# A change to a kernel

A Trainium2 kernel in raw Bass. Each change is traced through the code before it is run; then its result is given, and at the end why.

## The inputs

The reference program's inputs, by name, type and shape:

~~~text
x: float32 [6250, 128]
src: int32 [206250]
dst: int32 [206250]
edge_attr_16: float32 [206250, 16]
edge_attr_16_n2: float32 [206250, 16]
L0_gnn_weight: float32 [128, 128]
L0_gnn_bias: float32 [128]
L1_gnn_Wq: float32 [128, 64]
L1_gnn_Wang_k: float32 [128, 16]
L1_gnn_Wlin_k: float32 [128, 64]
L1_gnn_W1k: float32 [16, 64]
L1_gnn_b1k: float32 [64]
L1_gnn_W2k: float32 [64, 64]
L1_gnn_Wang_v: float32 [128, 16]
L1_gnn_Wlin_v: float32 [128, 128]
L1_gnn_W1v: float32 [16, 64]
L1_gnn_b1v: float32 [64]
L1_gnn_W2v: float32 [64, 128]
L1_gnn_Wdot: float32 [8, 8]
L1_gnn_Wout: float32 [128, 128]
~~~

## The kernel

This version passes the check below. Parts that the changes do not touch are left out, as marked.

~~~python
from contextlib import ExitStack
import numpy as np
import concourse.bass as bass
from concourse import mybir
F32 = mybir.dt.float32
BF16 = mybir.dt.bfloat16
F16 = mybir.dt.float16
I32 = mybir.dt.int32
F8 = mybir.dt.float8e4
FR = mybir.dt.float32r
U8 = mybir.dt.uint8
U16 = mybir.dt.uint16
# ... lines 13 to 15 left out
P = 128
D = 128
DQ = 64
H = 8
EA = 16
HID = 64
GT = 4
GE = GT * P
# ... lines 24 to 27 left out
ROW = D + 2 * H
EXACT = 63
SLOTS = 64
HI = 32
WT = 8
WE = WT * P
PER = 16
MARK = 2.0 ** -11
# ... lines 36 to 41 stand in the diff
    with eng.If(held == value):
        body()
def semaphores(nc, ctx):
    held = {}
    def sem(name):
        if name not in held:
            held[name] = ctx.enter_context(nc.semaphore(name))
        return held[name]
    return sem
def clear_spent(eng, spent):
    nums = sorted(spent)
# ... lines 53 to 68 left out
def program(nc, a, out):
    N = a["n_nodes"]
    NB = a["x"].shape[0] // P
    NP = NB * P
    TILES = a["src_cols"].shape[1]
    G = TILES // GT
    TRASH = NP * NB
    halves = [(0, NB // 2), (NB // 2, NB)]
    T_bytes = nc.dram_tensor("adjacency_bytes", [NP, P * SPAN], U8, kind="Internal").ap()
    T_full = nc.dram_tensor("adjacency_full", [(TRASH + WE) * P, 1], F32, kind="Internal").ap()
    parts = {kind: nc.dram_tensor(f"parts_{kind}", [2 * EA, G * GE], F32, kind="Internal").ap()
# ... lines 80 to 87 left out
    same_row = nc.dram_tensor("same_row", [1, G * GE], F32, kind="Internal").ap()
# ... lines 89 to 94 left out
    with ExitStack() as whole:
        def keep(name, shape, dt=F32):
            return whole.enter_context(nc.sbuf_tensor(name, shape, dt))
        ident = keep("ident", [P, P])
        dinv = keep("dinv", [P, NB])
        first_edge = keep("first_edge", [P, NB], I32)
        last_edge = keep("last_edge", [P, NB], I32)
        has_edges = keep("has_edges", [P, NB])
# ... lines 103 to 105 left out
        row_next = keep("row_next", [P, NB], I32)
        dinv_s = keep("dinv_s", [P, NB])
        src_s = keep("src_s", [P, TILES], I32)
# ... lines 109 to 117 stand in the diff
                     row_first, row_next, neg_table, keep_table, NB, G)
        with nc.sbuf_tensor("feats_hops", [P, NB, D], F32) as feats:
            propagate(nc, sem, a, T_bytes, crowded, 0, parts, q_first, ident, dinv_s, x_res, feats, by_block, NB, G)
            propagate_full(nc, sem, a, as_matrix(T_full), crowded, 1, in_order["feats"], ident, dinv, x_res, feats, by_block, NB, halves)
            first_layer(nc, a, sem, spent, NB, ident, x_res, feats, dinv_s, x1_table, q_first, q_place, q_table, G)
# ... lines 123 to 129 stand in the diff
            return ctx.enter_context(nc.sbuf_tensor("c_" + name, shape, dt))
# ... lines 131 to 148 stand in the diff
            nc.tensor.matmul(over[:, 0:1], ones[:], most[:], start=True, stop=True).then_inc(joined, 1)
# ... lines 150 to 163 stand in the diff
    M = -(-NB // 2)
    BATCH = 32
    NBATCH = P // BATCH
# ... lines 167 to 169 left out
    of_pair = [[b for b in (2 * m, 2 * m + 1) if b < NB] for m in range(M)]
    def gathered(m):
        return 16 * sum(len(of_pair[u]) for u in range(m % 2, m + 1, 2))
    stores = [[2 * len(of_pair[m]), 2 * len(of_pair[m])] for m in range(M)]
# ... lines 174 to 176 left out
    with ExitStack() as ctx:
        def sb(name, shape, kind=F32):
            return ctx.enter_context(nc.sbuf_tensor("lists_" + name, shape, kind))
# ... lines 180 to 200 stand in the diff
        count = sb("count", [P, NB])
        rows = [sb(f"rows{s}", [P, 2, GE], I32) for s in range(2)]
        runs = [sb(f"runs{s}", [P, 2, SLOTS, 2], I32) for s in range(2)]
        valid = [sb(f"valid{s}", [P, 2, SLOTS]) for s in range(2)]
        code = [sb(f"code{s}", [P, 2, SLOTS]) for s in range(2)]
        ci = [sb(f"ci{s}", [P, P], I32) for s in range(2)]
# ... lines 207 to 215 stand in the diff
        deg = sb("deg", [P, NB])
        root = sb("root", [P, NB])
        aside = sb("aside", [P, NB])
# ... lines 219 to 222 left out
        turn_ps = [ctx.enter_context(nc.psum_tensor(f"lists_turn_ps{s}", [P, 512], F32)) for s in range(2)]
        table_ps = [ctx.enter_context(nc.psum_tensor(f"lists_table_ps{s}", [P, 4, P], I32)) for s in range(2)]
        word_lo = [table_ps[s][:, 0, :] for s in range(2)]
# ... lines 226 to 232 stand in the diff
        pads_clear = sem("pads_clear")
        same_set = sem("same_set")
        same_out = sem("same_out")
        dve_prep = sem("dve_prep")
        signed = sem("counted")
        row_ready = sem("row_ready")
        rows_got = [sem("landed"), sem("landed1")]
        start_ready = sem("ready")
        runs_got = [sem("runs_got0"), sem("runs_got1")]
        coded = sem("operand_set")
        turned = sem("pe_for_dve")
        decoded = sem("psum_left_by_dve")
        hit = sem("masked")
        hot = sem("onehot")
        hot_used = sem("onehot_used")
        hot_by_pool = sem("hot_by_pool")
# ... lines 249 to 251 left out
        fin = sem("fin")
        rooted = sem("rooted")
        block = ctx.enter_context(nc.Block())
# ... lines 255 to 261 stand in the diff
                sp.dma_start(same_row.rearrange("o (p t) -> (o p) t", p=P), same_f[:]).then_inc(same_out, 16)
                for g in range(2 * M):
                    m, side = divmod(g, 2)
                    sp.wait_ge(evicted, (g + 1) * (STAGE // TILE))
                    for par, b in enumerate(of_pair[m]):
                        by_node = T.rearrange("(p b) s -> p b s", b=NB)[side * STAGE:(side + 1) * STAGE, b, :].rearrange(
                            "(i odd) (h l) -> odd h i l", odd=2, h=HI)
                        for odd in range(2):
                            q = (2 * odd + par) * HI
                            sp.dma_start(by_node[odd], staged[g % 3][q:q + HI, :, :]).then_inc(stored[g % 3], 16)
                for g in range(2 * M - 3, 2 * M):
                    sp.wait_ge(stored[g % 3], written(g))
                sp.wait_ge(same_out, 16)
            where(nc, sp, flag, value, body)
# ... lines 276 to 283 stand in the diff
                        act.wait_ge(signed, n_signed[0] - 1)
                    nc.scalar.activation(signs[n_signed[0] % 2][:, 0:n], src, ACT.Sign, bias=node_half[:, b:b + 1],
                                         scale=-1.0, accum_out=into[:, b:b + 1]).then_inc(signed, 1)
                    n_signed[0] += 1
                def count_rows(m):
                    for b in of_pair[m]:
                        sign(coarse[:], G, below_row, b)
                def count_inside(m, par):
                    sign(rows[m % 2][:, par, :], GE, below, of_pair[m][par])
                def evict(t):
                    g, at = divmod(t, STAGE // TILE)
                    n, last = divmod(t + 1, BATCH // TILE)
                    if last == 0:
                        act.wait_ge(hot_used, n)
                    else:
                        act.wait_ge(tiled, n * (BATCH // TILE - 1) + last)
# ... lines 300 to 307 stand in the diff
                                   rows_ps[t % 2][:, :, 0:4 * LO].rearrange("q s (r w) -> q s r w", w=LW)).then_inc(evicted, 1)
                for m in range(-5, M):
                    for part in range(4):
# ... lines 311 to 317 stand in the diff
                                act.wait_ge(rows_got[(m + 3) % 2], gathered(m + 3))
                            count_inside(m + 3, part - 1)
                act.wait_ge(fin, 1)
                nc.scalar.activation(root[:], deg[:], ACT.Sqrt).then_inc(rooted, 1)
            where(nc, act, flag, value, body)
# ... lines 323 to 366 stand in the diff
            where(nc, pool, flag, value, body)
        @block.vector
        def _(dve):
            def body():
                done = [0]
                def chain(ins):
                    done[0] += 1
                    ins.then_inc(dve_prep, 1)
                    dve.wait_ge(dve_prep, done[0])
                def find_row(m):
                    at = slice(2 * m, 2 * m + len(of_pair[m]))
                    dve.wait_ge(signed, signed_rows[m])
                    chain(nc.vector.tensor_scalar(row_raw[:, at], below_row[:, at], 0.5, G / 2 - 1.0, ALU.mult, ALU.add))
                    chain(nc.vector.tensor_scalar(row[:, at], row_raw[:, at], 0.0, None, ALU.max))
                    nc.vector.tensor_scalar(row_i[:, at], row_raw[:, at], 0.0, None, ALU.max).then_inc(row_ready, 1)
                def find_start(m):
                    at = slice(2 * m, 2 * m + len(of_pair[m]))
                    dve.wait_ge(signed, signed_inside[m])
# ... lines 385 to 388 left out
                def list_runs(m):
                    s = m % 2
                    dve.wait_ge(runs_got[s], gathered(m))
                    for par, b in enumerate(of_pair[m]):
                        ins = nc.vector.tensor_scalar(valid[s][:, par, :], runs[s][:, par, :, 1], node[:, b:b + 1], 0.0,
                                                      ALU.is_equal, ALU.add, accum_out=count[:, b:b + 1])
                        ins.then_inc(dve_prep, 1)
                        done[0] += 1
                    if len(of_pair[m]) == 1:
                        nc.vector.memset(valid[s][:, 1, :], 0.0).then_inc(dve_prep, 1)
                        done[0] += 1
                    dve.wait_ge(dve_prep, done[0])
# ... lines 401 to 405 left out
                    nc.vector.tensor_copy(code[s][:, 0:n, SLOTS - 1],
                                          self_code[:, 2 * m:2 * m + n]).then_inc(coded, 1)
                def decode(m):
                    s = m % 2
                    dve.wait_ge(turned, m + 1)
                    if m >= 2:
                        dve.wait_ge(hot, NBATCH * (m - 1))
                        dve.wait_ge(hot_by_pool, NBATCH * (m - 1))
# ... lines 414 to 416 left out
                    nc.vector.tensor_scalar(shift_lo[s][:], ci[s][:], 3, 3, ALU.bitwise_and, ALU.logical_shift_left)
                    nc.vector.tensor_scalar(word_hi[s], ci[s][:], 4, HW - 1, ALU.logical_shift_right, ALU.bitwise_and)
# ... lines 419 to 425 stand in the diff
                def one_hots(m, j):
                    s, d, n = m % 2, j * BATCH, m * NBATCH + j
                    if j == 0:
                        dve.wait_ge(decoded, m + 1)
                    if n >= 2:
                        dve.wait_ge(hot, n - 1)
# ... lines 432 to 439 stand in the diff
                    nc.vector.tensor_tensor(hot_lo[n % 3][:], hit_lo[n % 2][:], spread(byte_lo[s], d, LW),
# ... lines 441 to 464 stand in the diff
                    for j in range(NBATCH):
                        if m >= 0:
# ... lines 467 to 474 stand in the diff
                nc.vector.tensor_copy(aside[:], aside_i[:]).then_inc(fin, 1)
                chain(nc.vector.tensor_scalar(has_edges[:], count[:], 1.0, None, ALU.is_ge))
                dve.wait_ge(fin, 1)
                chain(nc.vector.tensor_tensor(shift[:], start[:, 0:NB], aside[:], ALU.subtract))
                chain(nc.vector.tensor_tensor(shift[:], shift[:], has_edges[:], ALU.mult))
                chain(nc.vector.tensor_tensor(first_edge[:], shift[:], aside[:], ALU.add))
                chain(nc.vector.scalar_tensor_tensor(out=final[:], in0=start[:, 0:NB], scalar=-1.0, in1=count[:],
                                                     op0=ALU.add, op1=ALU.add))
                chain(nc.vector.tensor_scalar(last_edge[:], final[:], 0.0, None, ALU.max))
                dve.wait_ge(rooted, 1)
                chain(nc.vector.reciprocal(dinv[:], root[:]))
            where(nc, dve, flag, value, body)
# ... lines 487 to 493 stand in the diff
                    if m >= 2:
                        pe.wait_ge(decoded, m - 1)
                    nc.tensor.transpose(turn_ps[s][:, 0:P], code[s][:].rearrange("p two e -> p (two e)"),
                                        ident[:]).then_inc(turned, 1)
                def multiply(m, j):
                    n = m * NBATCH + j
                    pe.wait_ge(hot, n + 1)
                    pe.wait_ge(hot_by_pool, n + 1)
                    his = hot_hi[n % 3][:].rearrange("p i w -> p (i w)").bitcast(F8)
                    los = hot_lo[n % 3][:].rearrange("p i w -> p (i w)").bitcast(F8)
                    for i in range(BATCH):
# ... lines 505 to 523 left out
def build_adjacency(nc, sem, a, T_flat, dt, parts, flag, value, q_first, same_row, ident, dinv, first_edge, last_edge,
                    has_edges, NB, NP, G, TRASH):
    TILES = G * GT
# ... lines 527 to 532 left out
    T = T_flat[0:NP * NP, :].rearrange("(d s) o -> d (s o)", s=NP)
    tag = "half_" if dt == F16 else "full_"
    with ExitStack() as ctx:
        def sb(name, shape, kind=F32):
            return ctx.enter_context(nc.sbuf_tensor(tag + name, shape, kind))
# ... lines 538 to 556 left out
        ones = sb("ones", [P, P])
# ... lines 558 to 566 left out
        part = sb("part", [P, WT])
# ... lines 568 to 579 left out
        before = sb("before", [P, NB])
# ... lines 581 to 587 left out
        same_f = sb("same_f", [P, TILES])
        dst_p = sb("dst_p", [P, TILES], I32)
        old_p = sb("old_p", [P, TILES], I32)
# ... lines 591 to 595 left out
        cols_in = sem("cols_in")
        pool_const = sem("pool_const")
        pool_step = sem("pool_step")
        paused = sem("paused")
        dve_prep = sem("dve_prep")
        zeros_set = sem("zeros_set")
        cleared = sem("cleared")
        row_in = [sem("hbm_in0"), sem("hbm_in1")]
# ... lines 604 to 620 left out
        same_set = sem("same_set")
        same_out = sem("same_out")
        q_cleared = sem("q_cleared")
        block = ctx.enter_context(nc.Block())
        @block.sync
        def _(sp):
            def body():
                sp.dma_start(src_i[:], a["src_cols"]).then_inc(cols_in, 16)
                sp.dma_start(bit[:], a["bit"]).then_inc(cols_in, 16)
                sp.dma_start(per_bit[:], a["per_bit"]).then_inc(cols_in, 16)
                sp.dma_start(dst_i[:], a["dst_cols"]).then_inc(cols_in, 16)
                sp.dma_start(dst_p[:], a["dst"].rearrange("o (p t) -> (o p) t", p=P)).then_inc(cols_in, 16)
                sp.dma_start(old_p[:], a["dst_before"].rearrange("o (p t) -> (o p) t", p=P)).then_inc(cols_in, 16)
                sp.wait_ge(same_set, 1)
                sp.dma_start(same_row.rearrange("o (p t) -> (o p) t", p=P), same_f[:]).then_inc(same_out, 16)
# ... lines 636 to 638 left out
                def both_keys(edges, s):
                    sp.dma_start(keys[s][0:NBITS, :],
                                 a["src"][:, edges].to_broadcast([NBITS, WE])).then_inc(row_in[s], 16)
# ... lines 642 to 659 left out
        def _(act):
            def body():
# ... lines 662 to 674 left out
                def halve(s):
                    nc.scalar.activation(halfs[s][:], masked[:], ACT.Identity, scale=per_bit[:],
                                         bias=minus_half[:]).then_inc(halved, 1)
                act.wait_ge(masked_n, 1)
                halve(0)
                def stored(kind, row):
                    rows = parts[kind][row * EA:(row + 1) * EA, :]
                    return rows.rearrange("f e -> (f e)").rearrange("(p c) -> p c", p=P)
                STORES = [[(n, kind, part_n)] for part_n in range(2) for n, kind in enumerate(("sh", "ea"))]
                def count_side(k, s):
# ... lines 685 to 687 left out
                    for j in range(WT):
# ... lines 689 to 691 left out
                        nc.scalar.activation(unused[0][j % 2][:], equal[j % 2][0][:], ACT.Relu, scale=4.0,
                                             bias=level[:, j // 4:j // 4 + 1],
                                             accum_out=counts[s][0][:, j:j + 1]).then_inc(counted[0], 1)
# ... lines 695 to 716 left out
        def _(pool):
            def body():
# ... lines 719 to 731 left out
                for j in range(4):
                    nc.gpsimd.affine_select(out=order[:, j, :], in_=order[:, j, :], compare_op=ALU.is_ge,
                                            fill=1.0 + MARK, base=-P * j, pattern=[[1, GE]],
                                            channel_multiplier=-1).then_inc(pool_const, 1)
# ... lines 736 to 751 left out
        def _(dve):
            def body():
                n_small = [0]
                def chain(ins):
                    n_small[0] += 1
                    ins.then_inc(dve_prep, 1)
                    dve.wait_ge(dve_prep, n_small[0])
# ... lines 759 to 790 left out
                def count_own(k, s):
# ... lines 792 to 797 left out
                    for j in range(WT):
# ... lines 799 to 801 left out
                        nc.vector.scalar_tensor_tensor(
                            out=unused[1][j % 2][:], in0=equal[j % 2][1][:], scalar=(BITS - 1) / 4.0,
                            in1=order[:, j % 4, :], op0=ALU.is_gt, op1=ALU.mult,
                            accum_out=counts[s][1][:, j:j + 1]).then_inc(counted[1], 1)
# ... lines 806 to 887 left out
def propagate(nc, sem, a, T, flag, value, parts, q_first, ident, dinv, x_res, feats, by_block, NB, G):
# ... lines 889 to 909 left out
    with ExitStack() as ctx:
        def sb(name, shape, dt=F32):
            return ctx.enter_context(nc.sbuf_tensor(name, shape, dt))
# ... lines 913 to 940 left out
        scaled = sem("staged")
# ... lines 942 to 944 left out
        block = ctx.enter_context(nc.Block())
# ... lines 946 to 970 left out
        def _(sp):
            def body():
                sp.dma_start(x_res[:], by_block(a["x_s"])).then_inc(x_in, 16)
                sp.wait_ge(zeros_set, 1)
                for m in range(TOTAL):
# ... lines 976 to 990 left out
                    if n is not None:
                        sp.wait_ge(e_cast, n + 1)
                        sp.wait_ge(e_taken, n + 1)
                        for part in range(2):
                            for kind_n, kind in enumerate(("sh", "ea")):
                                rows = flat(parts[kind][part * EA:(part + 1) * EA, :])
# ... lines 997 to 1096 left out
        def _(pool):
            def body():
                nc.gpsimd.memset(zeros_q[:], 0.0).then_inc(zeros_set, 1)
            where(nc, pool, flag, value, body)
        @block.vector
        def _(dve):
            def body():
# ... lines 1104 to 1115 left out
                def spread(v, b, n):
                    return v[:, b:b + n].unsqueeze(2).to_broadcast([P, n, D])
# ... lines 1118 to 1192 left out
def propagate_full(nc, sem, a, T, flag, value, in_order, ident, dinv, x_res, feats, by_block, NB, halves):
# ... lines 1194 to 1202 left out
    with ExitStack() as ctx:
        def sb(name, shape, dt=F32):
            return ctx.enter_context(nc.sbuf_tensor("full_" + name, shape, dt))
# ... lines 1206 to 1222 left out
        looped = sem("staged")
# ... lines 1224 to 1227 left out
        block = ctx.enter_context(nc.Block())
# ... lines 1229 to 1233 left out
        def _(sp):
            def body():
                sp.dma_start(x_res[:], by_block(a["x"])).then_inc(x_in, 16)
                def hop(k):
                    for m in range(STEPS):
                        half, b = divmod(m, NB)
                        b0, b1 = halves[half]
                        if m >= RING or not first(k):
                            sp.wait_ge(t_used, k * STEPS + m - RING + 1)
                        sp.dma_start(ring[m % RING][:, 0:(b1 - b0) * P],
                                     T[b * P:(b + 1) * P, b0 * P:b1 * P]).then_inc(t_in[m % RING], 16)
                in_hops(sp, hop)
                sp.wait_ge(final, 3)
                sp.dma_start(in_order.rearrange("(p b) d -> p b d", b=NB), feats[:]).then_inc(kept, 16)
                sp.wait_ge(kept, 16)
                sp.dma_start(feats[:], by_block(in_order)).then_inc(kept, 16)
                sp.dma_start(x_res[:], by_block(a["x_s"])).then_inc(kept, 16)
                sp.wait_ge(kept, 48)
            where(nc, sp, flag, value, body)
# ... lines 1253 to 1290 left out
        def _(act):
            def body():
                def hop(k):
                    for half in range(2):
                        for c, (lo, n) in enumerate(chunks[half]):
                            if c % 2 == 0:
                                chunk_ready(act, k, half, c)
                                at = halves[half][0] * P + lo
                                nc.scalar.copy(HT[:, at:at + n], acc[c][:, 0:n]).then_inc(by_act, 1)
                in_hops(act, hop)
            where(nc, act, flag, value, body)
        @block.gpsimd
        def _(pool):
            def body():
                nc.gpsimd.memset(feats[:], 0.0).then_inc(cleared, 1)
                pool.wait_ge(cleared, 1)
                def hop(k):
                    for q, (b, n) in enumerate(quads):
                        pool.wait_ge(looped, k * NQ + q + 1)
                        nc.gpsimd.tensor_tensor(feats[:, b:b + n, :], feats[:, b:b + n, :], S1[q % 2][:, 0:n, :],
                                                ALU.add).then_inc(s1_added, 1)
                in_hops(pool, hop)
            where(nc, pool, flag, value, body)
        @block.vector
        def _(dve):
            def body():
# ... lines 1317 to 1321 left out
                def hop(k):
# ... lines 1323 to 1328 left out
                    for q, (b, n) in enumerate(quads):
# ... lines 1330 to 1338 left out
                        last = nc.vector.tensor_tensor(U[:, b:b + n, :], S1[q % 2][:, 0:n, :],
# ... lines 1340 to 1354 left out
def first_layer(nc, a, whole_sem, spent, NB, ident, x_res, feats, dinv, x1_table, q_out, q_place, q_table, G):
    Q = [(b, min(4, NB - b)) for b in range(0, NB, 4)]
    NQ = len(Q)
    with ExitStack() as ctx:
        def sb(name, shape, dt=F32):
            return ctx.enter_context(nc.sbuf_tensor(f"l0_{name}", shape, dt))
# ... lines 1361 to 1364 left out
        def sem(name):
            held = ctx.enter_context(nc.semaphore(f"l0_{name}"))
            spent.append(held.num)
            return held
# ... lines 1369 to 1403 left out
        block = ctx.enter_context(nc.Block())
# ... lines 1405 to 1431 left out
        def _(pool):
            nc.gpsimd.memset(wdot[:], 0.0).then_inc(wdot_clear, 1)
            nc.gpsimd.memset(eps[:], EPS).then_inc(const, 1)
            for q, (b0, n) in enumerate(Q):
                pool.wait_ge(q_kept, q + 1)
                for b in range(b0, b0 + n):
                    nc.gpsimd.indirect_dma_start(
                        q_out, bass.IndirectOffsetOnAxis(ap=q_place[:, b:b + 1], axis=0),
                        q_all[:, b, :], None).then_inc(q_scattered, 16)
            pool.wait_ge(mid_set, 3)
            pool.wait_ge(q_tabled, 16)
            nc.gpsimd.indirect_dma_start(
                mid_q[:], None, q_table,
                bass.IndirectOffsetOnAxis(ap=mid_ix[:, 0:1], axis=0)).then_inc(mid_got, 16)
# ... lines 1446 to 1523 left out
        def _(dve):
# ... lines 1525 to 1530 left out
            def measure(q):
# ... lines 1532 to 1536 left out
                for j in range(n):
                    last = nc.vector.scalar_tensor_tensor(
# ... lines 1539 to 1572 left out
def locate_edges(nc, a, spent, ident, dinv, first_edge, last_edge, has_edges, by_place, dinv_s, src_s, fpos, q_place, row_first,
# ... lines 1574 to 1577 left out
    with ExitStack() as ctx:
        def sb(name, shape, dt=F32):
            return ctx.enter_context(nc.sbuf_tensor(f"s_{name}", shape, dt))
# ... lines 1581 to 1585 left out
        iota = sb("iota", [P, P])
        same = sb("same", [P, B, P])
# ... lines 1588 to 1607 left out
        counted = ctx.enter_context(nc.semaphore("s_counted"))
# ... lines 1609 to 1615 left out
        spent.extend(held.num for held in (tiles_in, chain_in, counted, steps, small, kept, stored, scanned, turn_done, copied, src_in,
                                              place_set, ordered_done, src_set, *out_done, *back_in))
        block = ctx.enter_context(nc.Block())
        quads = [(b, min(4, B - b)) for b in range(0, B, 4)]
        @block.sync
        def _(sp):
            sp.dma_start(by_place["dinv"].rearrange("(p b) -> p b", b=NB), dinv[:]).then_inc(out_done[0], 16)
            sp.dma_start(src_raw[:], a["src_cols"]).then_inc(src_in, 16)
            sp.dma_start(tile_dst[:].rearrange("p b e -> p (b e)"), a["tile_dst"]).then_inc(tiles_in, 16)
            sp.dma_start(tile_old[:].rearrange("p b e -> p (b e)"), a["tile_old"]).then_inc(tiles_in, 16)
            sp.dma_start(chain_dst[:], a["chain_dst"]).then_inc(chain_in, 16)
            sp.dma_start(chain_old[:], a["chain_old"]).then_inc(chain_in, 16)
            sp.wait_ge(out_done[0], 16)
            sp.dma_start(ordered[0][:], by_place["dinv"].rearrange("(t i) -> t i", i=P)).then_inc(back_in[0], 16)
            sp.wait_ge(place_set, 1)
            sp.dma_start(by_place["q_place"].rearrange("(p b) -> p b", b=NB), q_place_f[:]).then_inc(out_done[1], 16)
            sp.wait_ge(out_done[1], 16)
            sp.dma_start(ordered[1][:], by_place["q_place"].rearrange("(t i) -> t i", i=P)).then_inc(back_in[1], 16)
            sp.wait_ge(kept, 2)
            for table, src in ((keep_table, keep), (neg_table, neg)):
                sp.dma_start(table.rearrange("r c -> (r c)").rearrange("(p f) -> p f", p=P), src[:]).then_inc(stored, 16)
            sp.wait_ge(stored, 32)
        @block.gpsimd
        def _(pool):
            nc.gpsimd.iota(iota_i[:], [[1, P]], base=0, channel_multiplier=0).then_inc(counted, 1)
        @block.tensor
        def _(pe):
            pe.wait_ge(back_in[0], 16)
            nc.tensor.transpose(order_ps[0][:, 0:NB], ordered[0][:], ident[0:NB, 0:NB]).then_inc(ordered_done, 1)
            pe.wait_ge(back_in[1], 16)
            nc.tensor.transpose(order_ps[1][:, 0:NB], ordered[1][:], ident[0:NB, 0:NB]).then_inc(ordered_done, 1)
            pe.wait_ge(scanned, 1)
            for n, (b0, size) in enumerate(quads):
                for j in range(size):
                    tr = nc.tensor.transpose(turned[n][:, j * P:(j + 1) * P], spot[:, b0 + j, :], ident[:])
                tr.then_inc(turn_done, 1)
        @block.scalar
        def _(act):
            for n, into in enumerate((dinv_s, q_place)):
                act.wait_ge(ordered_done, n + 1)
                nc.scalar.copy(into[:], order_ps[n][:, 0:NB]).then_inc(copied, 1)
            for n, (b0, size) in enumerate(quads):
                act.wait_ge(turn_done, n + 1)
                nc.scalar.copy(fpos[:, b0 * P:(b0 + size) * P], turned[n][:, 0:size * P]).then_inc(copied, 1)
            act.wait_ge(copied, len(quads) + 2)
# ... lines 1661 to 1663 left out
            def chain(ins):
                done[0] += 1
                ins.then_inc(small, 1)
                dve.wait_ge(small, done[0])
# ... lines 1668 to 1718 left out
def edge_attention(nc, a, whole_sem, spent, parts, x1_table, src_ix, q_first, same_row, neg_table, keep_table, sums_table, ident,
                   fpos, G):
    N = G // 2
    BATCH = 4
    before = list(spent)
# ... lines 1724 to 1728 left out
    K = 2 * GT
    with ExitStack() as ctx:
        def sb(name, shape, dt=F32):
            return ctx.enter_context(nc.sbuf_tensor(f"e_{name}", shape, dt))
        def pair(name, shape, dt=F32):
            return [sb(f"{name}{s}", shape, dt) for s in range(2)]
        def sem(name):
            held = ctx.enter_context(nc.semaphore(f"e_{name}"))
            spent.append(held.num)
            return held
# ... lines 1739 to 1750 left out
        ones = sb("ones", [P, 2 * H])
# ... lines 1752 to 1754 left out
        iota = sb("iota", [P, P])
# ... lines 1756 to 1759 left out
        same = pair("same", [P, GE])
# ... lines 1761 to 1808 left out
        block = ctx.enter_context(nc.Block())
# ... lines 1810 to 2232 left out
def last_layer(nc, a, whole_sem, spent, sums_table, next_table, x1_table, ident, row_first, row_next, has_edges, x_res, out,
# ... lines 2234 to 2239 left out
    TILES = G * GT
# ... lines 2241 to 2248 left out
        def sb(name, shape, dt=F32):
            return ctx.enter_context(nc.sbuf_tensor(f"o_{name}", shape, dt))
        def sem(name):
            return ctx.enter_context(nc.semaphore(f"o_{name}"))
        def pair(name, shape):
            return [sb(f"{name}{s}", shape) for s in range(2)]
        rows = sb("rows", [P, NB, ROW])
# ... lines 2256 to 2267 left out
        ones = sb("ones", [H, D])
        spread = sb("spread", [H, D])
# ... lines 2270 to 2272 left out
        scale = [fall[:, n, :, :] for n in range(2)]
# ... lines 2274 to 2298 left out
        block = ctx.enter_context(nc.Block())
# ... lines 2300 to 2491 left out
            def chain(ins):
                done[0] += 1
                ins.then_inc(chained, 1)
                dve.wait_ge(chained, done[0])
# ... lines 2496 to 2572 left out
    dst = np.concatenate([np.asarray(inputs["dst"], np.int32), fill])
    v = {k: np.asarray(x) for k, x in inputs.items()}
    half = padded // (2 * GE)
# ... lines 2576 to 2621 left out
~~~

## The check

Each version is built for the chip and then run in the instruction-level simulator with its race detector on. The run must end, and the outputs must be finite and agree with the reference within bounds. A version can fail by a data race, a semaphore race, a deadlock, NaN or inf, wrong values, a read of memory that it has not written, or a refusal by the build. The simulator fills memory that was never written with NaN and refuses most reads of bytes that still belong to an earlier tile.

## Change 1, to the kernel above

~~~diff
--- before.py
+++ after.py
@@ -36,6 +36,7 @@
 BIT_16 = 88
 BIT_SIXTEENTH = 24
 SPAN = 64
+EARLY_PAIRS = 2
 LOW = 4
 def where(nc, eng, flag, value, body):
     held = eng.value_load(flag[0:1, 0:1], min_val=0, max_val=1)
@@ -109,9 +110,19 @@
         fpos = keep("fpos", [P, a["tile_dst"].shape[1]])
         crowded = keep("crowded", [P, 1], I32)
         spent = []
-        find_crowded(nc, a, crowded, spent)
         sem = semaphores(nc, whole)
-        build_by_lists(nc, sem, a, T_bytes, crowded, 0, same_row, ident, dinv, first_edge, last_edge, has_edges, NB, NP, G)
+        with ExitStack() as lists:
+            def listed(name, shape, dt=F32):
+                return lists.enter_context(nc.sbuf_tensor("lists_" + name, shape, dt))
+            coarse = listed("coarse", [P, G], I32)
+            node = listed("node", [P, NB])
+            node_half = listed("node_half", [P, NB])
+            row_cells = 2 * -(-NB // 2)
+            rows_by = [listed("below_row", [P, row_cells]), listed("row_raw", [P, row_cells]), listed("row", [P, row_cells]),
+                       listed("row_i", [P, row_cells], I32)]
+            find_crowded(nc, a, crowded, spent, coarse, node, node_half, rows_by, NB, G)
+            build_by_lists(nc, sem, a, T_bytes, crowded, 0, same_row, ident, dinv, first_edge, last_edge, has_edges, coarse, node,
+                           node_half, rows_by, NB, NP, G)
         build_adjacency(nc, sem, a, T_full, F32, parts, crowded, 1, q_first, same_row, ident, dinv, first_edge,
                         last_edge, has_edges, NB, NP, G, TRASH)
         locate_edges(nc, a, spent, ident, dinv, first_edge, last_edge, has_edges, by_place, dinv_s, src_s, fpos, q_place,
@@ -123,7 +134,7 @@
         edge_attention(nc, a, sem, spent, parts, x1_table, src_s, q_first, same_row, neg_table, keep_table, sums_table, ident,
                        fpos, G)
         last_layer(nc, a, sem, spent, sums_table, next_table, x1_table, ident, row_first, row_next, has_edges, x_res, out, NB, N, G)
-def find_crowded(nc, a, crowded, spent):
+def find_crowded(nc, a, crowded, spent, coarse, node, node_half, rows_by, NB, G):
     TILES = a["dst"].shape[1] // P
     with ExitStack() as ctx:
         def sb(name, shape, dt=F32):
@@ -131,18 +142,39 @@
         dst = sb("dst", [P, TILES], I32)
         later = sb("later", [P, TILES], I32)
         same = sb("same", [P, TILES])
+        node_i = sb("node_i", [P, NB], I32)
+        signs = [sb(f"signs{n}", [P, G], BF16) for n in range(2)]
+        below_row, row_raw, row, row_i = rows_by
         most = sb("most", [P, 1])
         ones = sb("ones", [P, P])
         over = ctx.enter_context(nc.psum_tensor("c_over", [P, 512], F32))
         loaded = ctx.enter_context(nc.semaphore("c_loaded"))
         compared = ctx.enter_context(nc.semaphore("c_compared"))
         joined = ctx.enter_context(nc.semaphore("c_joined"))
-        spent.extend(held.num for held in (loaded, compared, joined))
+        coarse_in = ctx.enter_context(nc.semaphore("c_coarse_in"))
+        numbered = ctx.enter_context(nc.semaphore("c_numbered"))
+        signed = ctx.enter_context(nc.semaphore("c_signed"))
+        found = ctx.enter_context(nc.semaphore("c_found"))
+        spent.extend(held.num for held in (loaded, compared, joined, coarse_in, numbered, signed, found))
         block = ctx.enter_context(nc.Block())
         @block.sync
         def _(sp):
             sp.dma_start(dst[:], a["dst"].rearrange("o (p t) -> (o p) t", p=P)).then_inc(loaded, 16)
+            sp.dma_start(coarse[:], a["dst_coarse"].to_broadcast([P, G])).then_inc(coarse_in, 16)
             sp.dma_start(later[:], a["dst_later"].rearrange("o (p t) -> (o p) t", p=P)).then_inc(loaded, 16)
+        @block.gpsimd
+        def _(pool):
+            nc.gpsimd.iota(node_i[:], [[P, NB]], base=0, channel_multiplier=1).then_inc(numbered, 1)
+        @block.scalar
+        def _(act):
+            act.wait_ge(compared, 1)
+            nc.scalar.activation(signs[1][:, 0:1], ones[:, 0:1], ACT.Sign).then_inc(signed, 1)
+            act.wait_ge(coarse_in, 16)
+            act.wait_ge(numbered, 3)
+            for b in range(2 * EARLY_PAIRS):
+                act.wait_ge(signed, b)
+                nc.scalar.activation(signs[b % 2][:], coarse[:], ACT.Sign, bias=node_half[:, b:b + 1], scale=-1.0,
+                                     accum_out=below_row[:, b:b + 1]).then_inc(signed, 1)
         @block.tensor
         def _(pe):
             pe.wait_ge(compared, 3)
@@ -150,14 +182,26 @@
         @block.vector
         def _(dve):
             nc.vector.memset(ones[:], 1.0).then_inc(compared, 1)
+            dve.wait_ge(numbered, 1)
+            nc.vector.tensor_copy(node[:], node_i[:]).then_inc(numbered, 1)
+            dve.wait_ge(numbered, 2)
+            nc.vector.tensor_scalar(node_half[:], node[:], -0.5, None, ALU.add).then_inc(numbered, 1)
             dve.wait_ge(loaded, 32)
             nc.vector.tensor_tensor(same[:], dst[:], later[:], ALU.is_equal).then_inc(compared, 1)
             dve.wait_ge(compared, 2)
             nc.vector.tensor_reduce(most[:], same[:], AX.X, ALU.max).then_inc(compared, 1)
             dve.wait_ge(joined, 1)
             nc.vector.tensor_scalar(crowded[:], over[:, 0:1], 0.5, None, ALU.is_gt).then_inc(compared, 1)
+            at = slice(0, 2 * EARLY_PAIRS)
+            dve.wait_ge(signed, 1 + 2 * EARLY_PAIRS)
+            nc.vector.tensor_scalar(row_raw[:, at], below_row[:, at], 0.5, G / 2 - 1.0, ALU.mult, ALU.add).then_inc(found, 1)
+            dve.wait_ge(found, 1)
+            nc.vector.tensor_scalar(row[:, at], row_raw[:, at], 0.0, None, ALU.max).then_inc(found, 1)
+            nc.vector.tensor_scalar(row_i[:, at], row_raw[:, at], 0.0, None, ALU.max).then_inc(found, 1)
+            dve.wait_ge(found, 3)
             dve.wait_ge(compared, 4)
-def build_by_lists(nc, sem, a, T, flag, value, same_row, ident, dinv, first_edge, last_edge, has_edges, NB, NP, G):
+def build_by_lists(nc, sem, a, T, flag, value, same_row, ident, dinv, first_edge, last_edge, has_edges, coarse, node,
+                   node_half, rows_by, NB, NP, G):
     LW = -(-NB // 2)
     LO = LOW * LW
     HW = HI // 4
@@ -180,21 +224,14 @@
         dst_p = sb("dst_p", [P, G * GT], I32)
         old_p = sb("old_p", [P, G * GT], I32)
         same_f = sb("same_f", [P, G * GT])
-        coarse = sb("coarse", [P, G], I32)
         ones = sb("ones", [P, P])
-        node_i = sb("node_i", [P, NB], I32)
-        node = sb("node", [P, NB])
-        node_half = sb("node_half", [P, NB])
         self_code = sb("self_code", [P, NB])
         iota_lo = sb("iota_lo", [P, LW], I32)
-        iota_hi = sb("iota_hi", [P, 2 * HW], I32)
-        one_byte = sb("one_byte", [P, 1], I32)
+        iota_hi = sb("iota_hi", [P, HW], I32)
+        one_byte = sb("one_byte", [P, 2], I32)
         signs = [sb(f"signs{n}", [P, GE], BF16) for n in range(2)]
-        below_row = sb("below_row", [P, 2 * M])
+        below_row, row_raw, row, row_i = rows_by
         below = sb("below", [P, 2 * M])
-        row = sb("row", [P, 2 * M])
-        row_raw = sb("row_raw", [P, 2 * M])
-        row_i = sb("row_i", [P, 2 * M], I32)
         inside = sb("inside", [P, 2 * M])
         start = sb("start", [P, 2 * M])
         start_i = sb("start_i", [P, 2 * M], I32)
@@ -207,9 +244,9 @@
         odd_lo = [sb(f"odd_lo{s}", [P, P], I32) for s in range(2)]
         shift_lo = [sb(f"shift_lo{s}", [P, P], I32) for s in range(2)]
         shift_hi = [sb(f"shift_hi{s}", [P, P], I32) for s in range(2)]
-        byte_hi = [sb(f"byte_hi{s}", [P, P], I32) for s in range(2)]
+        byte_hi = [sb(f"byte_hi{s}", [P, 2, P], I32) for s in range(2)]
         hit_lo = [sb(f"hit_lo{s}", [P, BATCH, LW], I32) for s in range(2)]
-        hit_hi = [sb(f"hit_hi{s}", [P, BATCH, 2 * HW], I32) for s in range(2)]
+        hit_hi = [sb(f"hit_hi{s}", [P, BATCH, HW], I32) for s in range(2)]
         hot_lo = [sb(f"hot_lo{s}", [P, BATCH, LW], I32) for s in range(3)]
         hot_hi = [sb(f"hot_hi{s}", [P, BATCH, 4 * HW], I32) for s in range(3)]
         staged = [sb(f"staged{s}", [P, STAGE // 2, LOW * SPAN], U8) for s in range(3)]
@@ -226,7 +263,6 @@
         byte_lo = [table_ps[s][:, 1, :] for s in range(2)]
         word_hi = [table_ps[s][:, 2, :] for s in range(2)]
         cols_in = sem("cols_in")
-        coarse_in = sem("hbm_in0")
         pool_step = sem("pool_step")
         pool_const = sem("pool_const")
         hot_clear = sem("cleared")
@@ -255,7 +291,6 @@
         @block.sync
         def _(sp):
             def body():
-                sp.dma_start(coarse[:], a["dst_coarse"].to_broadcast([P, G])).then_inc(coarse_in, 16)
                 sp.dma_start(dst_p[:], a["dst"].rearrange("o (p t) -> (o p) t", p=P)).then_inc(cols_in, 16)
                 sp.dma_start(old_p[:], a["dst_before"].rearrange("o (p t) -> (o p) t", p=P)).then_inc(cols_in, 16)
                 sp.wait_ge(same_set, 1)
@@ -276,8 +311,6 @@
         @block.scalar
         def _(act):
             def body():
-                act.wait_ge(coarse_in, 16)
-                act.wait_ge(dve_prep, 3)
                 n_signed = [0]
                 def sign(src, n, into, b):
                     if n_signed[0] >= 2:
@@ -300,8 +333,8 @@
                     if at == 0 and g >= 3:
                         act.wait_ge(stored[g % 3], written(g - 3))
                     half = TILE // 2
-                    if t == 0:
-                        act.wait_ge(pads_clear, 3)
+                    if at == 0 and g < 3:
+                        act.wait_ge(pads_clear, g + 1)
                     spans = staged[g % 3][:, at * half:(at + 1) * half, :].rearrange("q n c -> q (n c)").bitcast(U16)
                     spans = spans.rearrange("q (s r w) -> q s r w", s=2, w=SPAN // 2)
                     nc.scalar.copy(spans[:, :, :, 0:LW],
@@ -311,7 +344,7 @@
                         if m >= 0:
                             for i in range(P // TILE // 4):
                                 evict((m * 4 + part) * (P // TILE // 4) + i)
-                        if part == 0 and m + 5 < M:
+                        if part == 0 and EARLY_PAIRS <= m + 5 < M:
                             count_rows(m + 5)
                         if part in (1, 2) and 0 <= m + 3 < M and part - 1 < len(of_pair[m + 3]):
                             if part == 1:
@@ -323,44 +356,53 @@
         @block.gpsimd
         def _(pool):
             def body():
-                nc.gpsimd.iota(node_i[:], [[P, NB]], base=0, channel_multiplier=1).then_inc(pool_const, 1)
+                def fetch_rows(m):
+                    if m >= EARLY_PAIRS:
+                        pool.wait_ge(row_ready, m + 1 - EARLY_PAIRS)
+                    for par, b in enumerate(of_pair[m]):
+                        nc.gpsimd.indirect_dma_start(
+                            rows[m % 2][:, par, :], None, a["dst"].rearrange("o (g e) -> (o g) e", e=GE),
+                            bass.IndirectOffsetOnAxis(ap=row_i[:, b:b + 1], axis=0)).then_inc(rows_got[m % 2], 16)
+                def fetch_runs(m):
+                    pool.wait_ge(start_ready, m + 1)
+                    if m >= 2:
+                        pool.wait_ge(coded, m - 1)
+                    for par, b in enumerate(of_pair[m]):
+                        nc.gpsimd.indirect_dma_start(
+                            runs[m % 2][:, par, :, :].rearrange("p e two -> p (e two)"), None, a["pairs"],
+                            bass.IndirectOffsetOnAxis(ap=start_i[:, b:b + 1], axis=0)).then_inc(runs_got[m % 2], 16)
+                fetch_rows(0)
                 nc.gpsimd.memset(ones[:], 1.0).then_inc(pool_step, 1)
                 nc.gpsimd.iota(iota_lo[:], [[1, LW]], base=0, channel_multiplier=0).then_inc(pool_const, 1)
-                nc.gpsimd.iota(iota_hi[:], [[1, 2 * HW]], base=0, channel_multiplier=0).then_inc(pool_const, 1)
+                nc.gpsimd.iota(iota_hi[:], [[1, HW]], base=0, channel_multiplier=0).then_inc(pool_const, 1)
                 nc.gpsimd.iota(aside_i[:], [[P, NB]], base=G * GE, channel_multiplier=1).then_inc(pool_const, 1)
                 pool.wait_ge(pool_step, 1)
                 nc.gpsimd.affine_select(out=ident[:], in_=ones[:], compare_op=ALU.is_equal, fill=0.0, base=0,
                                         pattern=[[1, P]], channel_multiplier=-1).then_inc(pool_const, 1)
+                fetch_rows(1)
                 for s in range(3):
                     nc.gpsimd.memset(hot_hi[s][:], 0).then_inc(hot_clear, 1)
                 def hot_hi_of(m, j):
                     s, d, n = m % 2, j * BATCH, m * NBATCH + j
+                    if n == 0:
+                        pool.wait_ge(hot_clear, 3)
                     if n >= 3:
                         pool.wait_ge(hot_used, n - 2)
                     pool.wait_ge(hit, 2 * n + 2)
-                    nc.gpsimd.tensor_tensor(hot_hi[n % 3][:, :, 0:2 * HW], hit_hi[n % 2][:],
-                                            byte_hi[s][:, d:d + BATCH].unsqueeze(2).to_broadcast([P, BATCH, 2 * HW]),
-                                            ALU.mult).then_inc(hot_by_pool, 1)
-                for m in range(M + 4):
+                    nc.gpsimd.tensor_tensor(
+                        hot_hi[n % 3][:, :, 0:2 * HW].rearrange("p i (h w) -> p i h w", h=2),
+                        hit_hi[n % 2][:].unsqueeze(2).to_broadcast([P, BATCH, 2, HW]),
+                        byte_hi[s][:, :, d:d + BATCH].rearrange("p h i -> p i h").unsqueeze(3).to_broadcast([P, BATCH, 2, HW]),
+                        ALU.mult).then_inc(hot_by_pool, 1)
+                for m in range(2, M + 4):
                     if m >= 4:
                         hot_hi_of(m - 4, 0)
-                    if m < M:
-                        pool.wait_ge(row_ready, m + 1)
-                        for par, b in enumerate(of_pair[m]):
-                            nc.gpsimd.indirect_dma_start(
-                                rows[m % 2][:, par, :], None, a["dst"].rearrange("o (g e) -> (o g) e", e=GE),
-                                bass.IndirectOffsetOnAxis(ap=row_i[:, b:b + 1], axis=0)).then_inc(rows_got[m % 2], 16)
+                    if m < M + 2:
+                        fetch_runs(m - 2)
                     if m >= 4:
                         hot_hi_of(m - 4, 1)
-                    if 2 <= m < M + 2:
-                        u = m - 2
-                        pool.wait_ge(start_ready, u + 1)
-                        if u >= 2:
-                            pool.wait_ge(coded, u - 1)
-                        for par, b in enumerate(of_pair[u]):
-                            nc.gpsimd.indirect_dma_start(
-                                runs[u % 2][:, par, :, :].rearrange("p e two -> p (e two)"), None, a["pairs"],
-                                bass.IndirectOffsetOnAxis(ap=start_i[:, b:b + 1], axis=0)).then_inc(runs_got[u % 2], 16)
+                    if m < M:
+                        fetch_rows(m)
                     if m >= 4:
                         for j in range(2, NBATCH):
                             hot_hi_of(m - 4, j)
@@ -419,7 +461,8 @@
                     chain(nc.vector.tensor_scalar(shift_hi[s][:], ci[s][:], 12, 1, ALU.bitwise_and, ALU.logical_shift_left))
                     nc.vector.scalar_tensor_tensor(out=byte_lo[s], in0=odd_lo[s][:], scalar=BIT_SIXTEENTH, in1=shift_lo[s][:],
                                                    op0=ALU.bitwise_or, op1=ALU.logical_shift_left)
-                    nc.vector.tensor_tensor(byte_hi[s][:], one_byte[:].to_broadcast([P, P]), shift_hi[s][:],
+                    nc.vector.tensor_tensor(byte_hi[s][:], one_byte[:].unsqueeze(2).to_broadcast([P, 2, P]),
+                                            shift_hi[s][:].unsqueeze(1).to_broadcast([P, 2, P]),
                                             ALU.logical_shift_left).then_inc(decoded, 1)
                 def spread(v, d, n):
                     return v[:, d:d + BATCH].unsqueeze(2).to_broadcast([P, BATCH, n])
@@ -432,8 +475,8 @@
                         dve.wait_ge(hot_by_pool, n - 1)
                     nc.vector.tensor_tensor(hit_lo[n % 2][:], iota_lo[:].unsqueeze(1).to_broadcast([P, BATCH, LW]),
                                             spread(word_lo[s], d, LW), ALU.is_equal).then_inc(hit, 1)
-                    nc.vector.tensor_tensor(hit_hi[n % 2][:], iota_hi[:].unsqueeze(1).to_broadcast([P, BATCH, 2 * HW]),
-                                            spread(word_hi[s], d, 2 * HW), ALU.is_equal).then_inc(hit, 1)
+                    nc.vector.tensor_tensor(hit_hi[n % 2][:], iota_hi[:].unsqueeze(1).to_broadcast([P, BATCH, HW]),
+                                            spread(word_hi[s], d, HW), ALU.is_equal).then_inc(hit, 1)
                     if n >= 3:
                         dve.wait_ge(hot_used, n - 2)
                     dve.wait_ge(hit, 2 * n + 1)
@@ -441,24 +484,20 @@
                                             ALU.mult).then_inc(hot, 1)
                 signed_rows, signed_inside, n = {}, {}, 0
                 for m in range(-5, M):
-                    if m + 5 < M:
+                    if EARLY_PAIRS <= m + 5 < M:
                         n += len(of_pair[m + 5])
                         signed_rows[m + 5] = n
                     if 0 <= m + 3 < M:
                         n += len(of_pair[m + 3])
                         signed_inside[m + 3] = n
-                dve.wait_ge(pool_const, 1)
-                chain(nc.vector.tensor_copy(node[:], node_i[:]))
-                chain(nc.vector.tensor_scalar(node_half[:], node[:], -0.5, None, ALU.add))
+                def clear_pads(s):
+                    nc.vector.memset(staged[s][:].rearrange("q n c -> q (n c)").bitcast(I32), 0).then_inc(pads_clear, 1)
                 chain(nc.vector.tensor_scalar(self_code[:], node[:], -float(LATE), None, ALU.add))
-                chain(nc.vector.memset(one_byte[:], BIT_16))
-                for s in range(3):
-                    nc.vector.memset(staged[s][:].rearrange("q n c -> q (n c)").bitcast(I32), 0).then_inc(pads_clear, 1)
-                dve.wait_ge(cols_in, 32)
-                nc.vector.tensor_tensor(same_f[:], dst_p[:], old_p[:], ALU.is_equal).then_inc(same_set, 1)
-                dve.wait_ge(pool_const, 5)
-                dve.wait_ge(hot_clear, 3)
-                chain(nc.vector.tensor_scalar(iota_hi[SLOTS:P, :], iota_hi[SLOTS:P, :], -HW, None, ALU.add))
+                chain(nc.vector.memset(one_byte[:], 0))
+                for half in range(2):
+                    chain(nc.vector.memset(one_byte[half * SLOTS:(half + 1) * SLOTS, half:half + 1], BIT_16))
+                clear_pads(0)
+                clear_pads(1)
                 for m in range(-4, M):
                     if 0 <= m + 1 < M:
                         list_runs(m + 1)
@@ -467,8 +506,15 @@
                             one_hots(m, j)
                         if j == 0 and 0 <= m + 2 < M:
                             find_start(m + 2)
-                        if j == 0 and m + 4 < M:
+                        if j == 0 and EARLY_PAIRS <= m + 4 < M:
                             find_row(m + 4)
+                    if m == -2:
+                        clear_pads(2)
+                    if m == 0:
+                        dve.wait_ge(cols_in, 32)
+                        nc.vector.tensor_tensor(same_f[:], dst_p[:], old_p[:], ALU.is_equal).then_inc(same_set, 1)
+                    if m == -1:
+                        dve.wait_ge(pool_const, 4)
                     if 0 <= m + 1 < M:
                         decode(m + 1)
                 chain(nc.vector.tensor_scalar(deg[:], count[:], 1.0, None, ALU.add))
@@ -487,7 +533,7 @@
         @block.tensor
         def _(pe):
             def body():
-                pe.wait_ge(pool_const, 5)
+                pe.wait_ge(pool_const, 4)
                 def turn(m):
                     s = m % 2
                     pe.wait_ge(coded, m + 1)
~~~

### Trace

Step 1. Hunks in order.
- EARLY_PAIRS = 2 is added.
- `program`: coarse, node, node_half and four row tables move to a scope around both builders.
- `find_crowded`: gains node_i, signs, four semaphores, a coarse DMA, a Pool iota, five ScalarE activations and five VectorE ops.
- `build_by_lists` buffers: iota_hi and hit_hi go from 2*HW to HW columns, one_byte to [P, 2], byte_hi to [P, 2, P]; coarse_in goes.
- SP and ACT: the coarse DMA and two ACT waits go; pads_clear is waited per stage; count_rows starts at pair 2.
- Pool: fetch_rows(0) and (1) come early, fetch_runs comes before fetch_rows, the hot_clear wait moves to Pool, and the multiply has a split out view.
- VectorE: byte_hi is made per half, the prologue is reordered, and same_f is set after m == 0.
- PE: pool_const is 4.

Step 2. `find_crowded` counts. numbered: iota 1, tensor_copy 2 after wait 1, node_half 3 after wait 2; ACT waits 3. signed: the warm-up writes signs[1][:, 0:1] and gives 1. b=0 waits 0 and writes signs[0]; b=1 waits 1, so the warm-up is finished; b=2 waits 2, so b=0 is finished; b=3 waits 3. The total is 5, and VectorE waits `1 + 2 * EARLY_PAIRS` = 5. The warm-up reads ones after compared 1, the first increment, from its memset; later increments come from the same FIFO engine.

Step 3. Is row_i ready for Pool's unconditional fetch_rows(0)? row_raw gives found 1, which is waited; row and row_i bring 3, also waited before the block ends. Columns 0:4 are exactly pairs 0 and 1. The DMA belongs to the later Block, after the flag load that already depends on the earlier one. The tables share one scope spanning both functions, so names and bytes remain those of the writer. find_start(0) and (1) take their row columns from these writes too.

Step 4. The removed ACT waits covered coarse and node_half. node's first reader on VectorE in the builder, self_code, follows numbered 2.

Step 5. signed in the builder. ACT: m=-5 and -4 give nothing; m=-3 gives count_rows(2), then count_inside(0). The table: m=-3 sets signed_rows[2]=2, signed_inside[0]=4; m=-2 sets signed_rows[3]=6, signed_inside[1]=8. The guard is `EARLY_PAIRS <= m + 5 < M` on both sides, so the orders match through the last m.

Step 6. Row_ready and reuse of rows. fetch_rows(2) waits row_ready 1, from find_row(2) at VectorE m=-2. It overwrites rows[0], which count_inside(0) reads. Could ACT still be reading? In that trip find_start(0) comes first and has `dve.wait_ge(signed, signed_inside[m])` = 4, so both reads are over. fetch_rows(3) waits 2, behind find_start(1) at m=-1. fetch_rows(4) waits 3, behind find_start(2). Each rows_got wait asks for the full 16 per DMA of its parity, and the next pair on that semaphore starts only after this chain.

Step 7. Does the swapped Pool order deadlock? Pool m=2: fetch_runs(0) needs find_start(0), fed by early rows; then fetch_rows(2). VectorE m=-1: list_runs(0) needs those runs, then find_start(1), find_row(3). Pool m=3 needs just those. Pool m=4: hot_hi_of(0,0) needs hit 2 from VectorE m=0 j=0; fetch_runs(2) needs start_ready 3 from the same trip, which needs ACT's count_inside(2) at m=-1 and rows from Pool m=2. coded 1 is given by list_runs(0). Then hot_hi_of(0,1) releases n=3.
In a middle trip, fetch_runs(u) at Pool u+2 needs ACT iteration u-3 parts 1 and 2, whose evictions need batches of pair u-3, all handed over by Pool at u+1. At the end, `m < M + 2` gives fetch_runs(M-1), and the trips to M+3 do the hot batches of M-1. No cycle.

Step 8. pads_clear. Stages g=0,1 belong to pair 0 and wait 1 and 2, from clear_pads(0) and (1) in the prologue. g=2 is pair 1 and waits 3, from clear_pads(2) at VectorE m=-2. Each later tile of a stage follows the first on ACT.

Step 9. same_set now comes after VectorE's m=0 loop, and SP stores nothing before it. Could ACT hold that loop? The first store wait is `at == 0 and g >= 3`, so pair 1. VectorE m=0 needs no stage evicted, and of ACT only work up to m=-1. The suspected loop is open.

Step 10. Pool constants: iota_lo, iota_hi, aside, ident make 4. VectorE waits 4 at m=-1, before one_hots(0,0) and the final aside_i read; PE waits 4 before ident. hot_hi is written only by Pool: clears, `pool.wait_ge(hot_clear, 3)`, then products, and PE reads after hot_by_pool. The dropped VectorE wait guarded nothing it touches.

Step 11. Values. Formerly iota_hi was lowered by HW on partitions 64 up, putting their hits in columns 8 to 15. Now hit_hi has 8 columns; one_byte holds 88 at [0:64, 0] and [64:128, 1], else 0. The product puts column h*8+w nonzero only for h=0 below 64 and h=1 above. 0 shifted remains 0. 88 << 24 has few significant bits, so the multiply would be exact even in fp32. The three memsets are chained, with starts at 0 and 64.

Step 12. Legality of the Pool multiply. out free dims are [32,2,8] with steps 32,8,1; hit_hi 8,0,1; byte_hi 1,128,0. Three free dims each fit the three 3-D patterns the Trainium skill gives for tensor_tensor; partitions come from dim 0. All are SBUF int32. byte_hi[s] is rewritten in decode(m) after hot_by_pool 4(m-1), which is all of pair m-2.

Step 13. Space: byte_hi grows 1024 bytes per partition and hit_hi shrinks 2048, so the builder does not grow. Lines of clear_spent are left out; the four new numbers are put in spent, and all their final counts are waited.

Step 14. No fault was found. The riskiest new access is fetch_rows(2) into rows[0] with a shortened count, closed by find_start(0)'s signed wait ahead of find_row(2); next is the postponed same_set, closed by `g >= 3`. The forecast is a pass, with residual doubt about unseen lines and the new views.

Verdict before the run: it passes the check (chance of passing: 84 in 100).

### Result

The version passed the check. It also gave the right result on a Trainium2 chip.

## Why change 1 passed

A near version failed with a data race:

~~~text
RaceCondition: Serialization hazard (Pool instruction with Q7 core 4 reading SBUF partitions 64-79 then Pool instruction with Q7 core 0 reading SBUF partitions 64-79): the earlier instruction completes at semaphore $118 >= 64 and engine Pool has only waited for $118 >= 32 when the current instruction issues; two Q7 cores both reading, or both writing, the same 16 SBUF partitions at the same time can corrupt data and hang the Pool engine (seen on trn2 hardware). Make the Pool engine wait for the earlier instruction's completion before it issues the current one.
Earlier instruction:
[cut]
~~~

From that version to this one:

~~~diff
--- before.py
+++ after.py
@@ -229,5 +229,5 @@
         iota_lo = sb("iota_lo", [P, LW], I32)
         iota_hi = sb("iota_hi", [P, HW], I32)
-        one_byte = sb("one_byte", [P, 1], I32)
+        one_byte = sb("one_byte", [P, 2], I32)
         signs = [sb(f"signs{n}", [P, GE], BF16) for n in range(2)]
         below_row, row_raw, row, row_i = rows_by
@@ -245,5 +245,5 @@
         shift_lo = [sb(f"shift_lo{s}", [P, P], I32) for s in range(2)]
         shift_hi = [sb(f"shift_hi{s}", [P, P], I32) for s in range(2)]
-        byte_hi = [sb(f"byte_hi{s}", [P, P], I32) for s in range(2)]
+        byte_hi = [sb(f"byte_hi{s}", [P, 2, P], I32) for s in range(2)]
         hit_lo = [sb(f"hit_lo{s}", [P, BATCH, LW], I32) for s in range(2)]
         hit_hi = [sb(f"hit_hi{s}", [P, BATCH, HW], I32) for s in range(2)]
@@ -390,10 +390,9 @@
                         pool.wait_ge(hot_used, n - 2)
                     pool.wait_ge(hit, 2 * n + 2)
-                    for half in range(2):
-                        rows_of = slice(half * SLOTS, (half + 1) * SLOTS)
-                        ins = nc.gpsimd.tensor_tensor(
-                            hot_hi[n % 3][rows_of, :, half * HW:(half + 1) * HW], hit_hi[n % 2][rows_of, :, :],
-                            byte_hi[s][rows_of, d:d + BATCH].unsqueeze(2).to_broadcast([SLOTS, BATCH, HW]), ALU.mult)
-                    ins.then_inc(hot_by_pool, 1)
+                    nc.gpsimd.tensor_tensor(
+                        hot_hi[n % 3][:, :, 0:2 * HW].rearrange("p i (h w) -> p i h w", h=2),
+                        hit_hi[n % 2][:].unsqueeze(2).to_broadcast([P, BATCH, 2, HW]),
+                        byte_hi[s][:, :, d:d + BATCH].rearrange("p h i -> p i h").unsqueeze(3).to_broadcast([P, BATCH, 2, HW]),
+                        ALU.mult).then_inc(hot_by_pool, 1)
                 for m in range(2, M + 4):
                     if m >= 4:
@@ -463,5 +462,6 @@
                     nc.vector.scalar_tensor_tensor(out=byte_lo[s], in0=odd_lo[s][:], scalar=BIT_SIXTEENTH, in1=shift_lo[s][:],
                                                    op0=ALU.bitwise_or, op1=ALU.logical_shift_left)
-                    nc.vector.tensor_tensor(byte_hi[s][:], one_byte[:].to_broadcast([P, P]), shift_hi[s][:],
+                    nc.vector.tensor_tensor(byte_hi[s][:], one_byte[:].unsqueeze(2).to_broadcast([P, 2, P]),
+                                            shift_hi[s][:].unsqueeze(1).to_broadcast([P, 2, P]),
                                             ALU.logical_shift_left).then_inc(decoded, 1)
                 def spread(v, d, n):
@@ -494,5 +494,7 @@
                     nc.vector.memset(staged[s][:].rearrange("q n c -> q (n c)").bitcast(I32), 0).then_inc(pads_clear, 1)
                 chain(nc.vector.tensor_scalar(self_code[:], node[:], -float(LATE), None, ALU.add))
-                chain(nc.vector.memset(one_byte[:], BIT_16))
+                chain(nc.vector.memset(one_byte[:], 0))
+                for half in range(2):
+                    chain(nc.vector.memset(one_byte[half * SLOTS:(half + 1) * SLOTS, half:half + 1], BIT_16))
                 clear_pads(0)
                 clear_pads(1)
~~~

The risk sits in Pool's multiply in `hot_hi_of`, where partitions 0-63 and 64-127 need different columns of `hot_hi`. The near version issued one `nc.gpsimd.tensor_tensor` per half over `rows_of`. With `half` at 1 the operands start at partition 64, so Q7 core 0 reads partitions 64-79. An earlier Pool instruction read them with core 4.

That earlier instruction is likely an indirect DMA gather over all partitions: 16 per gather and two gathers per full pair make 32 and then 64. The message does not name the pair. Pool had waited only for `$118 >= 32`, and `pool.wait_ge(hit, 2 * n + 2)` covers only gathers whose data VectorE or ScalarE had already waited for, which did not include this one.

The deciding rule, that two cores both reading the same 16 partitions need a completion wait, comes from the message. The Trainium skill's GPSIMD engine page adds that consecutive Pool instructions are no barrier between cores.

Here `hit_hi[n % 2][:]`, `byte_hi[s][:, :, d:d + BATCH]` and `hot_hi[n % 3][:, :, 0:2 * HW]` all start at partition 0, so core 4 keeps partitions 64-79. The choice of half moves into data: `one_byte` is 88 only at `[0:64, 0]` and `[64:128, 1]`, so the wrong half's product is zero. VectorE's memset starting at partition 64 involves no Q7 core.

The trace in hindsight. The forecast was right. Steps 6 to 9 close the ordering risks and step 11 closes the values. Steps 11 and 12 cover the deciding multiply but never ask which Q7 core reads which partitions, the one hazard the near run shows, so the pass is only partly explained.

Step 1 is false in "move to a scope around both builders": `with ExitStack() as lists:` holds `find_crowded` and `build_by_lists`; `build_adjacency` stands outside it.

Step 12 took the limit of three free dimensions from VectorE material, a guess for Pool; the build and the chip run settle that these views are accepted. Step 13 rested partly on left-out lines. The doubt about the new views is settled by the result.

To carry over. When a Pool compute instruction is split by partition range, count its Q7 cores from each operand's start partition and check that a wait or an explicit drain on Pool covers every earlier Pool instruction, gathers included, in which another core did the same to those 16 partitions (both reading, or both writing). Two reads are enough for the hazard.
